# A change to a kernel

A Trainium2 kernel in raw Bass. Each change is traced through the code before it is run; then its result is given, and at the end why.

## The inputs

From the reference program:

~~~python
kernel_name = 'mk_adaln_d1_jaxref_r4_52f4b9'
_drawn_inputs = setup_inputs
def setup_inputs(seed: int=0):
    np.random.seed(seed)
    _w = jnp.asarray
    def _L0_attn_setup():
        import jax, jax.numpy as jnp
        import numpy as np
        EPS = 1e-15
        HEAD_DIM = 32
        PAD_VAL = 1.0
        key = jax.random.key(seed)
        k1, k2, k3, k4 = jax.random.split(key, 4)
        B, N, C = (2, 1024, 512)
        s = 1.0 / np.sqrt(C).astype(np.float32)
        x = jax.random.normal(k1, (B, N, C), jnp.float32)
        w_qkv = jax.random.normal(k2, (3 * C, C), jnp.float32) * s
        w_proj = jax.random.normal(k3, (C, C), jnp.float32) * s
        b_proj = jax.random.normal(k4, (C,), jnp.float32) * 0.01
        return {'x': x, 'w_qkv': w_qkv, 'w_proj': w_proj, 'b_proj': b_proj}
    _L0_attn_in = _L0_attn_setup()
    def _L0_ffn_setup():
        import jax, jax.numpy as jnp
        import numpy as np
        TOP_K = 2
        key = jax.random.key(seed)
        ks = jax.random.split(key, 4)
        G, S, F, E, H = (4, 512, 512, 8, 512)
        return {'x': jax.random.normal(ks[0], (G, S, F), dtype=jnp.float32), 'router_logits': jax.random.normal(ks[1], (F, E), dtype=jnp.float32) * 0.02, 'gating_einsum': jax.random.normal(ks[2], (E, 2, H, F), dtype=jnp.float32) * 0.02, 'linear': jax.random.normal(ks[3], (E, H, F), dtype=jnp.float32) * 0.02, 'per_expert_scale': jnp.ones((E,), dtype=jnp.float32), 'router_scale': jnp.ones((F,), dtype=jnp.float32)}
    _L0_ffn_in = _L0_ffn_setup()
    _L0_c = _w((lambda *s: np.random.randn(*s).astype(np.float32) * 0.05)(2, 512))
    _L0_wmod = _w((lambda *s: np.random.randn(*s).astype(np.float32) * 0.05)(512, 6 * 512) * 512 ** (-0.5))
    _d = {'L0_attn_x': _L0_attn_in['x'], 'L0_attn_w_qkv': _L0_attn_in['w_qkv'], 'L0_attn_w_proj': _L0_attn_in['w_proj'], 'L0_attn_b_proj': _L0_attn_in['b_proj'], 'L0_ffn_router_logits': _L0_ffn_in['router_logits'], 'L0_ffn_gating_einsum': _L0_ffn_in['gating_einsum'], 'L0_ffn_linear': _L0_ffn_in['linear'], 'L0_ffn_per_expert_scale': _L0_ffn_in['per_expert_scale'], 'L0_ffn_router_scale': _L0_ffn_in['router_scale'], 'L0_c': _L0_c, 'L0_wmod': _L0_wmod}
    _x0 = _d['L0_attn_x']
    _d['L0_attn_x'] = jax.random.normal(jax.random.fold_in(jax.random.key(seed), 1), (2, 4096, 512), dtype=_x0.dtype)
    del _x0
    return _d
def setup_inputs(seed=0):
    import zlib
    import numpy as np
    out = dict(_drawn_inputs(seed))
    spreads = {'L0_ffn_per_expert_scale': (1.0, 0.6), 'L0_ffn_router_scale': (1.0, 0.6)}
    factors = {'L0_attn_w_qkv': 8.0,
     'L0_attn_w_proj': 7.993,
     'L0_attn_b_proj': 8.0,
     'L0_ffn_router_logits': 6.807,
     'L0_ffn_gating_einsum': 5.853,
     'L0_ffn_linear': 5.858,
     'L0_c': 4.628,
     'L0_wmod': 4.646}
    for name, (base, spread) in spreads.items():
        noise = np.random.default_rng([zlib.crc32(name.encode()), seed]).standard_normal(out[name].shape)
        drawn = base * np.exp(spread * noise) if base else spread * noise
        out[name] = jnp.asarray(drawn.astype(out[name].dtype))
    for name, factor in factors.items():
        out[name] = (out[name] * factor).astype(out[name].dtype)
    return out
~~~

## The kernel

This version passes the check below. Parts that the changes do not touch are left out, as marked.

~~~python
from contextlib import ExitStack
import numpy as np
import concourse.bass as bass
from concourse import mybir
F32 = mybir.dt.float32
F32R = mybir.dt.float32r
BF16 = mybir.dt.bfloat16
I32 = mybir.dt.int32
U32 = mybir.dt.uint32
ALU = mybir.AluOpType
ACT = mybir.ActivationFunctionType
AX = mybir.AxisListType
P = 128
B, S, C = 2, 4096, 512
E, H = 8, 512
HEAD = 32
NT = B * S
FC = C // P
GT = 512
TPG = GT // P
NG = NT // GT
GPB = NG // B
HG = C // P
HEADS = C // HEAD
LN_EPS = 1e-5
DEN_EPS = 1e-15
RMS_EPS = 1e-6
VW = 132
EW = FC * 2 * H + (H // P) * C
DOWN = FC * 2 * H
QW = 1536
QPE = EW // QW
CAP = NT + P
ROW = 528
W_AT, TOK_AT = C, C + E
# ... lines 36 to 41 stand in the diff
    if isinstance(value, int) and value <= 0:
        return
    eng.wait_ge(sem, value)
class Steps:
    def __init__(self, eng, sem, each):
        self.eng, self.sem, self.each = eng, sem, each
    def begin(self, turn, missing=0):
        self.base, self.n, self.at = turn * self.each - missing, 0, {}
    def did(self, ins, name=None):
        self.n += 1
        self.at[name] = self.n
        ins.then_inc(self.sem, 1)
    def after(self, name, wait=at_least):
        wait(self.eng, self.sem, self.base + self.at[name])
    def settle(self, wait=at_least):
        wait(self.eng, self.sem, self.base + self.n)
    def end(self, missing=0):
        assert self.n == self.each - missing, (self.n, self.each)
def build(nc, x, c_t, wmod, wqkv, wproj, b_proj, r_w, r_scale, pes, moe_w, out):
    qd = nc.dram_tensor("q_rows", (NG * P, FC * GT), F32, kind="Internal").ap()
    wd = nc.dram_tensor("expert_split", (E * QPE * P, 2 * QW), F32, kind="Internal").ap()
    mod_d = nc.dram_tensor("mod_rows", (B, 6 * C), F32, kind="Internal").ap()
    xs = nc.dram_tensor("expert_rows", (E * CAP + P, ROW), F32, kind="Internal").ap()
    keep, ph1, ph2, ph3 = ExitStack(), ExitStack(), ExitStack(), ExitStack()
    def sb(stack, name, shape, dt, side=None):
        return stack.enter_context(nc.sbuf_tensor(name, shape, dt, side=side) if side else nc.sbuf_tensor(name, shape, dt))
    def sem(name):
        return keep.enter_context(nc.semaphore(name))
    bank = [keep.enter_context(nc.psum_tensor(f"bank{i}", [P, 512], F32)) for i in range(8)]
    ident = sb(keep, "ident", [P, P], F32)
    before = sb(keep, "before", [P, P], BF16)
# ... lines 73 to 78 left out
    item_no = sb(keep, "item_no", [P, ITEMS], F32)
# ... lines 80 to 84 left out
    kv = sb(keep, "kv", [P, B, HG, VW], F32)
# ... lines 86 to 90 left out
    tables = sb(keep, "tables", [P, 3, ITEMS], I32)
    padrow = sb(keep, "padrow", [P, ROW], F32)
    pad_to = sb(keep, "pad_to", [P, E], U32)
    wq = [sb(ph1, f"wq_{k}", [P, 3 * FC * C], F32R) for k in ("hi", "lo")]
    raw = sb(ph1, "raw", [P, 2, QW], F32)
    sp_hl = [sb(ph1, f"split_{k}", [P, QW], F32R) for k in ("hi", "lo")]
    xg = sb(ph1, "xg", [P, TPG, C], F32)
    hf = [sb(ph1, f"hf{i}", [P, FC, P], F32) for i in range(2)]
    h_t = [[sb(ph1, f"h_t{i}_{k}", [P, FC, GT], F32R) for k in ("hi", "lo")] for i in range(2)]
    k_sb = [sb(ph1, f"k_sb{i}", [P, C], F32) for i in range(2)]
    v_sb = [sb(ph1, f"v_sb{i}", [P, HG, VW], F32) for i in range(2)]
    qf = [sb(ph1, f"qf{i}", [P, FC, GT], F32) for i in range(2)]
    mod_stage = [sb(ph1, f"mod_stage{i}", [P, FC, C], F32) for i in range(3)]
    mod_stage = [*mod_stage[:2], *mod_stage, qf[1]]
    modbc_flat = modbc[:, :, :, :].rearrange("p b m n -> p (b m n)")
    mod_row = modbc_flat[0:B, 0:6 * C].rearrange("b (m n) -> b m n", m=6)
    mod_tmp = modbc_flat[0:B, 6 * C:7 * C]
    c_sb = sb(ph1, "c_sb", [P, FC * B], F32)
    c_exp = sb(ph1, "c_exp", [P, FC * B], F32)
    silu_c = sb(ph1, "silu_c", [P, FC * B], F32)
    st = sb(ph1, "st", [P, TPG, 6], F32)
    mv = sb(ph1, "mv", [P, TPG, 2], F32)
    ve = sb(ph1, "ve", [P, TPG], F32)
    lnv = sb(ph1, "lnv", [P, TPG], F32)
    y0 = sb(ph1, "y0", [P, TPG], F32)
# ... lines 116 to 125 stand in the diff
    sel = sb(ph2, "sel", [HEADS, C], F32R)
    den = sb(ph2, "den", [HEADS, GT], F32)
    rec0 = sb(ph2, "rec0", [HEADS, GT], F32)
    rec = sb(ph2, "rec", [HEADS, GT], F32)
    rec_hl = [sb(ph2, f"rec_{k}", [HEADS, GT], F32R) for k in ("hi", "lo")]
    onf = [sb(ph2, f"onf{i}", [P, GT], F32) for i in range(2)]
    x1 = sb(ph2, "x1", [P, TPG, C], F32)
    lnt = [sb(ph2, f"lnt{i}", [P, C], F32) for i in range(2)]
    rows = [sb(ph2, f"rows{i}", [P, TPG, ROW], F32) for i in range(2)]
    qb_spare = [rows[0][:, t, 0:C] for t in range(TPG)]
    h2t = sb(ph2, "h2t", [P, TPG, C], F32)
    sq_out = sb(ph2, "sq_out", [P, C], F32)
    lg_t = sb(ph2, "lg_t", [E, GT], F32)
    ss = sb(ph2, "ss", [P, TPG], F32)
    st2 = sb(ph2, "st2", [P, TPG, 6], F32)
    mv2 = sb(ph2, "mv2", [P, TPG, 2], F32)
    ve2, ln2, y2, na2, nb2, rstd2 = (sb(ph2, f"ln2_{i}", [P, TPG], F32) for i in range(6))
    ve3, ln3, y3, na3, nb3, rs3 = (sb(ph2, f"rms_{i}", [P, TPG], F32) for i in range(6))
    lg, mx, dl, ex, em, ip, wts, pos = (sb(ph2, f"route_{i}", [P, TPG, E], F32) for i in range(8))
    oh = sb(ph2, "oh", [P, 2, TPG, E], F32)
    chosen = sb(ph2, "chosen", [P, 2, TPG, E], F32)
    destf = sb(ph2, "destf", [P, 2, TPG], F32)
    ix = sb(ph2, "ix", [P, TPG, E], U32)
    ixf = sb(ph2, "ixf", [P, 2, TPG], F32)
    mkb = sb(ph2, "mkb", [P, TPG, E], BF16)
    se, rse, rn, rng, rrn = (sb(ph2, f"sum_{i}", [P, TPG], F32) for i in range(5))
    dest = [sb(ph2, f"dest{i}", [P, 2, TPG], U32) for i in range(2)]
    cnt, ntl, cend = (sb(ph2, f"cnt_{i}", [P, E], F32) for i in range(3))
    cnti = sb(ph2, "cnti", [P, E], I32)
    ntli = sb(ph2, "ntli", [P, E], I32)
    it_e, it_r, it_t, it_k = (sb(ph2, f"it_{i}", [P, ITEMS], F32) for i in range(4))
    ph2.close()
    wbuf = sb(ph3, "wbuf", [P, 2 * 2 * EW], F32R)
    xrow = [sb(ph3, f"xrow{i}", [P, ROW], F32) for i in range(RING)]
    x_t = [sb(ph3, f"x_t_{k}", [P, C], F32R) for k in ("hi", "lo")]
    act_t = [sb(ph3, f"act_t_{k}", [P, H], F32R) for k in ("hi", "lo")]
    gact = sb(ph3, "gact", [P, H], F32)
# ... lines 163 to 174 stand in the diff
    Y_B, H2_B, RB_B, D_B, R_B = bank[0:2], bank[2:4], bank[4:6], bank[6], bank[7]
    M_B = bank[2:6]
    XT_B, HT_B, G_B, U_B, O_B = bank[0], bank[1], bank[2], bank[3], bank[4]
    s_c, s_x, s_const = sem("c_loaded"), sem("x_loaded"), sem("const_loaded")
    s_raw, s_mod = [sem("raw_even"), sem("raw_odd")], [sem(f"wmod{m}_loaded") for m in range(6)]
    s_modst, s_modbc = sem("mod_stored"), sem("modbc_loaded")
    s_qst, s_wst, s_zst = sem("q_stored"), sem("split_stored"), sem("zero_stored")
    s_passed = sem("waits_passed")
    s_id, s_vset, s_cexp, s_silu, s_modpe, s_modrow, s_colpe, s_col = (
        sem("ident_ready"), sem("vector_setup"), sem("c_exp_ready"), sem("silu_ready"), sem("mod_product"),
        sem("mod_row_ready"), sem("mod_col_turned"), sem("mod_col_ready"))
    s_gab = sem("gab_ready")
    s_hi, s_lo, s_elo = sem("split_hi"), sem("qkv_split_lo"), sem("expert_split_lo")
    s_var, s_seed, s_z, s_ln = sem("var_ready"), sem("rstd_seed"), sem("z_ready"), sem("ln1_step")
# ... lines 189 to 196 left out
    s_den, s_dene, s_aden, s_rec0, s_recstep, s_rec, s_rechi, s_reclo, s_rb, s_on = (
# ... lines 198 to 202 left out
    s_lgp, s_lgt, s_lg = sem("logits_done"), sem("logits_taken"), sem("logits_turned")
    s_var3, s_seed3, s_aln3, s_ex, s_dl = sem("rms_ready"), sem("rms_seed"), sem("scalar_rms_step"), sem("exp_ready"), sem("logits_less_max")
    s_mk, s_rank, s_ranku = sem("mask_ready"), sem("rank_done"), sem("rank_taken")
    s_rowm, s_free, s_dest, s_scat = sem("row_numbers"), sem("rows_free"), sem("dest_ready"), sem("rows_scattered")
    s_it, s_pad0, s_pad, s_padi = sem("item_step"), sem("first_pads_scattered"), sem("pads_scattered"), sem("pad_rows_ready")
    s_w, s_xt, s_xthi, s_xtlo, s_meta = sem("weights_loaded"), sem("x_turned"), sem("x_hi_ready"), sem("x_lo_ready"), sem("meta_kept")
    s_xr = [sem(f"rows{i}_loaded") for i in range(RING)]
    s_g, s_u, s_ga, s_h, s_ht, s_hthi, s_htlo = sem("gate_done"), sem("up_done"), sem("gelu_ready"), sem("act_ready"), sem("act_turned"), sem("act_hi_ready"), sem("act_lo_ready")
    s_o, s_cur, s_gb0, s_gbr, s_or, s_add = sem("down_done"), sem("cur_ready"), sem("gb0_ready"), sem("gb_rows_step"), sem("out_rows_ready"), sem("rows_added")
    def wait_apart(eng, sem, value):
        at_least(eng, sem, value)
        if not isinstance(value, int):
            eng.sem_inc(s_passed, 1)
    def group_rows(t, g):
# ... lines 217 to 233 stand in the diff
    assert (ITEMS - 3) % RING == 0
    def batch_of(g):
        return g // GPB if isinstance(g, int) else (g >> 3) & 1
    assert GPB == 8
    def phase1_over(eng):
        eng.wait_ge(s_kv, 2 * NG)
        eng.wait_ge(s_qst, 16 * NG)
        eng.wait_ge(s_wst, 32 * E * QPE)
        eng.wait_ge(s_gab, B)
    def phase2_over(eng):
        eng.wait_ge(s_scat, SCAT * NG)
        eng.wait_ge(s_pad0, 16)
        eng.wait_ge(s_x1st, 16 * NG)
        eng.wait_ge(s_zst, 32)
        eng.wait_ge(s_it, ITEM_STEPS)
# ... lines 249 to 251 left out
    def _(sp):
# ... lines 253 to 269 left out
        def load_expert_raw(g, s):
# ... lines 271 to 274 left out
            sp.dma_start(raw[:, s, :], moe_w[bass.ds((2 * g + s) * P, P), :]).then_inc(s_raw[s], 16)
        def store_expert(g, s):
            sp.wait_ge(s_elo, 2 * g + s + 1)
            for k in range(2):
                sp.dma_start(wd[bass.ds((2 * g + s) * P, P), k * QW:(k + 1) * QW], f32(sp_hl[k][:, :])).then_inc(s_wst, 16)
# ... lines 280 to 286 left out
        def group1(g, par, last=False):
# ... lines 288 to 294 left out
            sp.dma_start(qd[bass.ds(g * P, P), :], qf[par][:, :, :].rearrange("p f t -> p (f t)")).then_inc(s_qst, 16)
# ... lines 296 to 300 left out
        with sp.Fori(1, (NG - 2) // 2) as j:
# ... lines 302 to 305 left out
        def load_q(g, par):
            wait_apart(sp, s_q2, 16 * g)
            wait_apart(sp, s_on, HG * (g - 1))
            sp.dma_start(qb[par][:, :, :].rearrange("p f t -> p (f t)"), qd[bass.ds(g * P, P), :]).then_inc(s_q2, 16)
        def load_x(g, par):
            wait_apart(sp, s_x2, 16 * g)
            sp.dma_start(xb[par][:, :, :], group_rows(x, g)).then_inc(s_x2, 16)
        load_q(0, 0)
        load_x(0, 0)
        load_q(1, 1)
        load_x(1, 1)
        sp.wait_ge(s_padi, 1)
        sp.dma_start(out[NT:NT + P, :], padrow[:, 0:C]).then_inc(s_zst, 16)
        sp.wait_ge(s_padi, 2)
        sp.dma_start(xs[E * CAP:E * CAP + P, :], padrow[:, :]).then_inc(s_zst, 16)
        def group2(g, par):
            more = has(g, 2)
            if more:
                load_q(g + 2, par)
            sp.wait_ge(s_x1, TPG * (g + 1))
# ... lines 326 to 339 stand in the diff
            if not isinstance(i, int) or i >= RING:
                sp.wait_ge(s_xt, i - RING + 1)
                wait_apart(sp, s_meta, i - RING + 1)
            r = sp.value_load(tables[0:1, 0, bass.ds(i, 1)], min_val=0, max_val=E * CAP)
            sp.dma_start(xrow[at][:, :], xs[bass.ds(r, P), :]).then_inc(s_xr[at], 16)
        def next_weights(i):
            e = sp.value_load(tables[0:1, 1, bass.ds(i, 1)], min_val=0, max_val=E - 1)
            e_after = sp.value_load(tables[0:1, 1, bass.ds(i + 1, 1)], min_val=0, max_val=E - 1)
            of_e = sp.value_load(tables[0:1, 2, bass.ds(i, 1)], min_val=0, max_val=ITEMS)
            def piece(q):
                wait_apart(sp, s_w, 16 * QPE * (e + 1))
                wait_apart(sp, s_o, i)
                nxt = sp.value_load(tables[0:1, 1, bass.ds(i, 1)], min_val=0, max_val=E - 2) + 1
                load_piece(nxt, nxt & 1, q)
            with sp.If(e > 0):
                with sp.If(e < E - 1):
                    with sp.If(of_e < 1):
                        for q in range(QPE // 2):
                            piece(q)
                        with sp.If(e_after > e):
                            for q in range(QPE // 2, QPE):
                                piece(q)
                    with sp.If(of_e > 0):
                        with sp.If(of_e < 2):
                            for q in range(QPE // 2, QPE):
# ... lines 365 to 367 left out
        for i in range(1, RING):
            load_rows(i, i)
        sp.wait_ge(s_w, 16 * QPE)
        for q in range(QPE):
            load_piece(1, 1, q)
        load_rows(RING, 0)
        def step(i, at):
            load_rows(i, at)
            next_weights(i - RING)
        first = RING + 1
        with sp.Fori(0, (ITEMS - first) // RING) as j:
            for u in range(RING):
                step(first + RING * j + u, (first + u) % RING)
        for i in range(ITEMS - (ITEMS - first) % RING, ITEMS):
            step(i, i % RING)
        for i in range(ITEMS - RING, ITEMS - 1):
            next_weights(i)
        sp.wait_ge(s_add, 16 * ITEMS)
    @block.gpsimd
    def _(pool):
# ... lines 388 to 398 left out
        pool.affine_select(out=blocks, in_=blocks, compare_op=ALU.is_ge, fill=0.0, base=0,
                           pattern=[[-HEAD, P // HEAD], [0, HEAD]], channel_multiplier=1).then_inc(s_id, 1)
        pool.wait_ge(s_id, 8)
        pool.affine_select(out=blocks, in_=blocks, compare_op=ALU.is_ge, fill=0.0, base=HEAD - 1,
                           pattern=[[HEAD, P // HEAD], [0, HEAD]], channel_multiplier=-1).then_inc(s_id, 1)
        pool.affine_select(out=inhead[:, :, :], in_=inhead[:, :, :], compare_op=ALU.is_ge, fill=0.0, base=0,
                           pattern=[[P, FC], [-HEAD, HEADS]], channel_multiplier=1).then_inc(s_id, 1)
        pool.wait_ge(s_id, 10)
        pool.affine_select(out=inhead[:, :, :], in_=inhead[:, :, :], compare_op=ALU.is_ge, fill=0.0, base=HEAD - 1,
# ... lines 408 to 412 left out
        pool.iota(item_no[:, :], [[1, ITEMS]], base=0, channel_multiplier=0, allow_small_or_imprecise_dtypes=True).then_inc(s_id, 1)
# ... lines 414 to 429 left out
        for b in range(B):
            pool.tensor_tensor(gab[:, b, :], modbc[:, b, 0, :], bproj[:, :], ALU.mult).then_inc(s_gab, 1)
        with pool.Fori(1, NG) as g:
# ... lines 433 to 438 left out
        pool.tensor_scalar(padrow[:, TOK_AT:TOK_AT + 1].bitcast(I32), lane[:, :], float(NT), None, ALU.add).then_inc(s_padi, 1)
        def add_bias(g, par):
            pool.wait_ge(s_x2, 16 * (g + 1))
            for t in range(TPG):
                b = batch_of(g)
                row = gab[:, b, :] if isinstance(b, int) else gab[:, bass.ds(b, 1), :].rearrange("p a n -> p (a n)")
                pool.tensor_tensor(xb[par][:, t, :], xb[par][:, t, :], row, ALU.add).then_inc(s_xb, 1)
        def low_on(g, par, j):
            pool.wait_ge(s_onhi, HG * g + j + 1)
            pool.tensor_tensor(on[par][1][:, j, :], onf[j % 2][:, :], f32(on[par][0][:, j, :]), ALU.subtract).then_inc(s_onlo, 1)
        pool.memset(sel_f[:, :], 1.0).then_inc(s_sel, 1)
        pool.wait_ge(s_sel, 1)
        pool.affine_select(out=sel_f[:, :], in_=sel_f[:, :], compare_op=ALU.is_ge, fill=0.0, base=0,
                           pattern=[[1, C]], channel_multiplier=-HEAD).then_inc(s_sel, 1)
        pool.wait_ge(s_sel, 2)
        pool.affine_select(out=sel_f[:, :], in_=sel_f[:, :], compare_op=ALU.is_ge, fill=0.0, base=HEAD - 1,
# ... lines 455 to 457 left out
        def number_rows(g, par):
# ... lines 459 to 462 left out
            pool.tensor_scalar(tok_no[:, :], tok_no[:, :], float(GT), None, ALU.add).then_inc(s_rowm, 1)
        def scatter(g, par):
            at_least(pool, s_scat, SCAT * g)
            pool.wait_ge(s_dest, g + 1)
            wait_apart(pool, s_rowm, 2 * g + 1)
            for t in range(TPG):
                for k in range(2):
                    pool.indirect_dma_start(out=xs, out_offset=bass.IndirectOffsetOnAxis(dest[par][:, k, t:t + 1], 0),
                                            in_=rows[par][:, t, :], in_offset=None).then_inc(s_scat, 16)
        def group2(g, par):
            if not isinstance(g, int) or g >= 2:
                pool.wait_ge(s_scat, SCAT * (g - 1))
# ... lines 475 to 480 left out
                low_on(g + 1, 1 - par, 3)
            if not isinstance(g, int) or g:
                scatter(g - 1, 1 - par)
            number_rows(g, par)
        add_bias(0, 0)
        for j in range(HG):
            low_on(0, 0, j)
        run_groups2(pool, group2)
        pool.wait_ge(s_padi, 3)
        def pad(e):
            return pool.indirect_dma_start(out=xs, out_offset=bass.IndirectOffsetOnAxis(pad_to[:, e:e + 1], 0),
                                           in_=padrow[:, :], in_offset=None)
        pad(0).then_inc(s_pad0, 16)
        scatter(NG - 1, 1)
# ... lines 495 to 508 stand in the diff
        act.preload_act_table_set("natural_log_exp_and_others")
        act.wait_ge(s_c, 16)
        act.activation(c_exp[:, :], c_sb[:, :], ACT.Exp, scale=-1.0).then_inc(s_cexp, 1)
        def split_hi(turn, half, dst):
            act.wait_ge(s_raw[half], 16 * (turn + 1))
            act.activation(dst, raw[:, half, :], ACT.Copy).then_inc(s_hi, 1)
        def expert_hi(g, s):
            at_least(act, s_wst, 32 * (2 * g + s))
            split_hi(FC // 2 + g, s, sp_hl[0][:, :])
        aln = Steps(act, s_aln, 1)
        def seed1(g):
            aln.begin(g)
            act.wait_ge(s_var, g + 1)
            aln.did(act.activation(lnv[:, :], ve[:, :], ACT.Ln))
# ... lines 523 to 535 left out
        def group1(g, par, last=False):
# ... lines 537 to 554 left out
        with act.Fori(1, (NG - 2) // 2) as j:
# ... lines 556 to 573 left out
        def rec_hi(g):
            act.wait_ge(s_rec, g + 1)
            at_least(act, s_rb, HG * g)
            act.activation(rec_hl[0][:, :], rec[:, :], ACT.Copy).then_inc(s_rechi, 1)
        def on_hi(g, par, j):
            act.wait_ge(s_on, HG * g + j + 1)
            at_least(act, s_y, TPG * (g - 1))
            act.activation(on[par][0][:, j, :], onf[j % 2][:, :], ACT.Copy).then_inc(s_onhi, 1)
# ... lines 582 to 595 left out
        def h2t_copy(g, t):
            act.wait_ge(s_h2t, TPG * g + t + 1)
            act.activation(h2t[:, t, :], H2_B[t % 2][:, :], ACT.Copy).then_inc(s_h2te, 1)
        def logits_out(g):
            act.wait_ge(s_lgp, g + 1)
            at_least(act, s_lg, g)
            act.activation(lg_t[:, :], D_B[0:E, :], ACT.Copy).then_inc(s_lgt, 1)
        def rms_seed(g):
            aln3.begin(g)
            act.wait_ge(s_var3, g + 1)
            aln3.did(act.activation(ln3[:, :], ve3[:, :], ACT.Ln))
            aln3.settle()
            act.activation(y3[:, :], ln3[:, :], ACT.Exp, scale=-0.5).then_inc(s_seed3, 1)
            aln3.end()
        def exps(g):
            act.wait_ge(s_dl, g + 1)
            act.activation(ex[:, :, :], dl[:, :, :], ACT.Exp).then_inc(s_ex, 1)
        def group2(g, par):
            before_it = not isinstance(g, int) or g > 0
            if before_it:
                rms_seed(g - 1)
# ... lines 617 to 636 stand in the diff
            if before_it:
                exps(g - 1)
            seed2(g, 1)
            if has(g, 2):
                den_out(g + 2)
            square(g, 2, par)
            square(g, 3, par)
        for b in range(B):
            for a in range(HG):
                act.wait_ge(s_mf, HG * b + a + 1)
                act.activation(kvp[0][:, b, a, :], qb_spare[a][:, :], ACT.Copy).then_inc(s_mhi, 1)
            if b == 0:
                den_out(0)
        rec_hi(0)
        den_out(1)
        for j in range(HG):
            on_hi(0, 0, j)
        run_groups2(act, group2)
        rms_seed(NG - 1)
        for t in range(TPG):
            h2t_copy(NG - 1, t)
        logits_out(NG - 1)
# ... lines 659 to 673 left out
        def gb_rows(i):
            act.wait_ge(s_cur, 2 * (i + 1))
            act.activation(gb0[:, :], modbc[:, 0, 3, :], ACT.Copy, scale=in_b0[:, 0:1]).then_inc(s_gb0, 1)
# ... lines 677 to 679 left out
        def item(i, at):
            gelu(i)
            act_hi(i - 1)
            if not isinstance(i, int) or i < ITEMS - 1:
                x_hi(i + 1)
            gb_rows(i - 1)
        run_items(act, item)
        act_hi(ITEMS - 1)
        gb_rows(ITEMS - 1)
    @block.vector
    def _(dve):
        tt, ts, stt = dve.tensor_tensor, dve.tensor_scalar, dve.scalar_tensor_tensor
# ... lines 692 to 699 left out
        setup.did(ts(c_exp[:, :], c_exp[:, :], 1.0, None, ALU.add))
# ... lines 701 to 703 left out
        tt(silu_c[:, :], c_sb[:, :], c_exp[:, :], ALU.mult).then_inc(s_silu, 1)
        lns = Steps(dve, s_ln, 2 * TPG + 3)
        def stats1(g):
# ... lines 707 to 714 left out
            ts(ve[:, :], mv[:, :, 1], LN_EPS, None, ALU.add).then_inc(s_var, 1)
            dve.wait_ge(s_seed, g + 1)
            newton(lns, y0[:, :], ve[:, :], nt1[:, :], nt2[:, :])
            for t in range(TPG):
                ts(xg[:, t, :], xg[:, t, :], mv[:, t, 0:1], nt2[:, t:t + 1], ALU.subtract, ALU.mult).then_inc(s_z, 1)
            lns.end()
        def newton(steps, y, v, a, res):
            steps.did(tt(a, y, y, ALU.mult))
            steps.settle()
            steps.did(stt(a, a, -0.5, v, ALU.mult, ALU.mult))
            steps.settle()
            steps.did(stt(res, a, 1.5, y, ALU.add, ALU.mult))
            steps.settle()
        def turn1(g, t, par):
            dve.wait_ge(s_T, TPG * g + t + 1)
            at_least(dve, s_hlo, TPG * g + t - 1)
            for f in range(FC):
                at = f * B + batch_of(g)
                last = ts(hf[t % 2][:, f, :], T_B[t % 2][:, f * P:(f + 1) * P], modcol[:, bass.ds(FC * B + at, 1)],
                          modcol[:, bass.ds(at, 1)], ALU.mult, ALU.add)
# ... lines 735 to 738 left out
        def split_lo(turn, half, hi, lo):
            dve.wait_ge(s_hi, 2 * turn + half + 1)
            dve.wait_ge(s_raw[half], 16 * (turn + 1))
            tt(lo, raw[:, half, :], f32(hi), ALU.subtract).then_inc(s_lo, 1)
        def mod_part(m):
# ... lines 744 to 747 left out
            elif m in (1, 4):
                ts(mod_row[:, m, :], src, 1.0, None, ALU.add).then_inc(s_modrow, 1)
            else:
                setup.did(ts(mod_tmp[:, :], src, 0.0, 2.0, ALU.is_ge, ALU.mult))
                setup.settle()
                setup.did(ts(mod_tmp[:, :], mod_tmp[:, :], -1.0, None, ALU.add))
                setup.settle()
                setup.did(tt(mod_row[:, m, :], src, mod_tmp[:, :], ALU.mult))
                setup.settle()
                stt(mod_row[:, m, :], mod_row[:, m, :], 0.25, mod_tmp[:, :], ALU.max, ALU.mult).then_inc(s_modrow, 1)
# ... lines 758 to 771 left out
        def group1(g, par, last=False):
            if not last:
                stats1(g + 1)
            for t in range(TPG):
# ... lines 776 to 779 left out
                dve.tensor_copy(v_sb[t % 2][:, :, 0:P], V_B[:, :].rearrange("p (a n) -> p a n", a=HG)).then_inc(s_ve, 1)
            dve.wait_ge(s_vk, TPG * (g + 1))
            dve.wait_ge(s_kv, NG + g)
            for a in range(2):
                b = batch_of(g)
                acc = (kv[:, b, 2 * a:2 * a + 2, 0:P + 1] if isinstance(b, int) else
                       kv[:, bass.ds(b, 1), 2 * a:2 * a + 2, 0:P + 1].rearrange("p b a n -> p (b a) n"))
# ... lines 787 to 793 left out
        with dve.Fori(1, (NG - 2) // 2) as j:
# ... lines 795 to 800 left out
        mask = headmask[:, :].unsqueeze(1).to_broadcast([P, HG, P])
        for b in range(B):
            tt(x1[:, b, :].rearrange("p (a n) -> p a n", a=HG), kv[:, b, :, 0:P], mask, ALU.mult).then_inc(s_kvm, 1)
        for b in range(B):
            tt(ksums[:, b, :, :], inhead[:, :, :], kv[:, b, :, P:P + 1].to_broadcast([P, HG, HEADS]), ALU.mult).then_inc(s_prep, 1)
        tt(rw[:, :, :], rw[:, :, :], rscale[:, :].unsqueeze(2).to_broadcast([P, FC, E]), ALU.mult).then_inc(s_prep, 1)
        def ksum_of(g):
# ... lines 808 to 811 left out
            dve.tensor_copy(ksum_now[:, :, :], ksums[:, b, :, :] if isinstance(b, int) else
                            ksums[:, bass.ds(b, 1), :, :].rearrange("p a f h -> p (a f) h")).then_inc(s_ksum, 1)
        rst = Steps(dve, s_recstep, 1)
        def recip(g):
# ... lines 816 to 818 left out
            rst.did(stt(den[:, :], den[:, :], -1.0, rec0[:, :], ALU.mult, ALU.mult))
            rst.settle()
            stt(rec[:, :], den[:, :], 2.0, rec0[:, :], ALU.add, ALU.mult).then_inc(s_rec, 1)
# ... lines 822 to 825 left out
        def divide(g, par, j):
            dve.wait_ge(s_rb, HG * g + j + 1)
            at_least(dve, s_onlo, HG * g + j - 1)
            tt(onf[j % 2][:, :], RB_B[j % 2][:, :], qb[par][:, j, :], ALU.mult).then_inc(s_on, 1)
        ksum_of(0)
        for b in range(B):
            for a in range(HG):
                dve.wait_ge(s_mp, HG * b + a + 1)
                at_least(dve, s_mlo, HG * (b - 1) + a + 1)
                tt(qb_spare[a][:, :], M_B[a][:, :], modbc[:, b, 0, :], ALU.mult).then_inc(s_mf, 1)
            for a in range(HG):
                dve.wait_ge(s_mhi, HG * b + a + 1)
# ... lines 838 to 847 left out
        def residual(g, t, par):
# ... lines 849 to 852 left out
            tt(x1[:, t, :], Y_B[t % 2][:, :], xb[par][:, t, :], ALU.add).then_inc(s_x1, 1)
# ... lines 854 to 861 left out
        def var2(half):
            h = halves(half)
            turn.after(f"moments{2 * half + 1}")
            ts(ve2[:, h], mv2[:, h, 1], LN_EPS, None, ALU.add).then_inc(s_var2, 1)
        def seed_squared(g, half):
            h = halves(half)
            dve.wait_ge(s_seed2, 2 * g + half + 1)
            turn.did(tt(na2[:, h], y2[:, h], y2[:, h], ALU.mult), f"yy{half}")
        def seed_error(half):
            h = halves(half)
            turn.after(f"yy{half}")
            turn.did(stt(na2[:, h], na2[:, h], -0.5, ve2[:, h], ALU.mult, ALU.mult), f"vyy{half}")
        def rstd2_of(half):
            h = halves(half)
            turn.after(f"vyy{half}")
            turn.did(stt(rstd2[:, h], na2[:, h], 1.5, y2[:, h], ALU.add, ALU.mult), f"rstd{half}")
        def mod_row_of(g, k):
            b = batch_of(g)
            return modbc[:, b, k, :] if isinstance(b, int) else modbc[:, bass.ds(b, 1), k, :].rearrange("p a n -> p (a n)")
        def centred(g, t):
# ... lines 882 to 884 left out
            turn.did(stt(lnt[t % 2][:, :], x1[:, t, :], mv2[:, t, 0:1], mod_row_of(g, 2), ALU.subtract, ALU.mult), f"centred{t}")
        def normed(g, t, par):
            if t == 0:
                dve.wait_ge(s_free, g + 1)
            turn.after(f"centred{t}")
            if t % 2 == 0:
                turn.after(f"rstd{t // 2}")
            stt(rows[par][:, t, 0:C], lnt[t % 2][:, :], rstd2[:, t:t + 1], mod_row_of(g, 1), ALU.mult, ALU.add).then_inc(s_h2, 1)
        def rms_var(g):
            dve.wait_ge(s_sq, TPG * (g + 1))
            ts(ve3[:, :], ss[:, :], 1.0 / C, RMS_EPS, ALU.mult, ALU.add).then_inc(s_var3, 1)
        def rms_seed_squared(g):
            dve.wait_ge(s_seed3, g + 1)
            turn.did(tt(na3[:, :], y3[:, :], y3[:, :], ALU.mult), "yy_rms")
        def rms_seed_error():
            turn.after("yy_rms")
            turn.did(stt(na3[:, :], na3[:, :], -0.5, ve3[:, :], ALU.mult, ALU.mult), "vyy_rms")
        def rms():
            turn.after("vyy_rms")
            turn.did(stt(rs3[:, :], na3[:, :], 1.5, y3[:, :], ALU.add, ALU.mult), "rms")
        def logits(g):
            dve.wait_ge(s_lg, g + 1)
            turn.after("rms")
            turn.did(stt(lg[:, :, :], R_B[:, 0:TPG * E].rearrange("p (t e) -> p t e", e=E), float(np.float32(C) ** np.float32(-0.5)),
                       per_row(rs3[:, :]), ALU.mult, ALU.mult), "logits")
# ... lines 910 to 934 left out
        def exp_chosen(g):
            dve.wait_ge(s_mk, g + 1)
            turn.did(tt(em[:, :, :], ex[:, :, :], mkb[:, :, :], ALU.mult), "exp_chosen")
# ... lines 938 to 940 left out
        def probs():
            turn.after("exp_sum_recip")
            turn.did(tt(ip[:, :, :], em[:, :, :], per_row(rse[:, :]), ALU.mult), "probs")
# ... lines 944 to 946 left out
        def scaled():
            turn.did(tt(wts[:, :, :], ip[:, :, :], per_expert(pes_bc[:, :]), ALU.mult), "scaled")
        def renorm_guard():
            turn.after("renorm")
            turn.did(stt(rng[:, :], rn[:, :], 0.0, rn[:, :], ALU.is_le, ALU.add), "guarded")
# ... lines 952 to 954 left out
        def weights(par):
            turn.after("renorm_recip")
            turn.did(tt(rows[par][:, :, W_AT:W_AT + E], wts[:, :, :], per_row(rrn[:, :]), ALU.mult), "weights")
# ... lines 958 to 963 left out
        def places_chosen():
            turn.after("places")
            turn.did(tt(chosen[:, :, :, :], pos[:, :, :].unsqueeze(1).to_broadcast([P, 2, TPG, E]), oh[:, :, :, :], ALU.mult), "chosen")
# ... lines 967 to 969 left out
        def destinations(par):
            turn.after("two_places")
            dve.tensor_copy(dest[par][:, :, :], destf[:, :, :]).then_inc(s_dest, 1)
        def group2(g, par):
            router = not isinstance(g, int) or g > 0
            last = not has(g, 1)
            turn.begin(g, ROUTE_STEPS if router else 0)
            if router:
# ... lines 978 to 983 left out
            if router:
                rms_seed_squared(g - 1)
            sums(g, 0)
            if router:
# ... lines 988 to 991 left out
            if router:
# ... lines 993 to 1006 left out
            normed(g, 0, par)
            moments(2)
            normed(g, 1, par)
            if router:
# ... lines 1011 to 1013 left out
            if router:
# ... lines 1015 to 1017 left out
            if router:
# ... lines 1019 to 1024 left out
            if router and not last:
                exp_sum(g - 1)
            sums(g, 3)
            if router and not last:
# ... lines 1029 to 1031 left out
            if router and not last:
                probs()
            var2(1)
            centred(g, 2)
            if router:
                places(g - 1)
            seed_squared(g, 1)
            if router and not last:
                renorm()
            centred(g, 3)
            seed_error(1)
            if router:
                places_chosen()
            if router and not last:
                renorm_guard()
                scaled()
            rstd2_of(1)
            if router:
# ... lines 1050 to 1065 stand in the diff
                recip(g + 2)
            turn.end(0 if router else ROUTE_STEPS)
        def finish_weights():
            exp_sum_recip()
            probs()
            renorm()
            scaled()
            renorm_guard()
            renorm_recip()
        rec_lo(0)
        for j in range(HG):
            divide(0, 0, j)
        recip(1)
        run_groups2(dve, group2)
        turn.begin(NG, ROUTE_STEPS)
# ... lines 1081 to 1094 left out
        weights(1)
# ... lines 1096 to 1099 left out
        destinations(1)
# ... lines 1101 to 1108 left out
        ts(pad_to[:, :], next_row[:, :], lane[:, 0:1], None, ALU.add).then_inc(s_padi, 1)
        step(tt(cnt[:, :], next_row[:, :], list_at[:, :], ALU.subtract))
        step(ts(cnti[:, :], cnt[:, :], 1.0, float(P - 1), ALU.max, ALU.add))
        step(ts(ntli[:, :], cnti[:, :], P.bit_length() - 1, None, ALU.arith_shift_right))
# ... lines 1113 to 1116 left out
        lies = [h2t[:, 0:2, :].rearrange("p a n -> p (a n)")[:, 0:ITEMS * (E - 1)].rearrange("p (i e) -> p i e", e=E - 1),
                h2t[:, 2:4, :].rearrange("p a n -> p (a n)")[:, 0:ITEMS * (E - 1)].rearrange("p (i e) -> p i e", e=E - 1)]
        def all_experts(ap):
            return ap[:, 0:E - 1].unsqueeze(1).to_broadcast([P, ITEMS, E - 1])
        step(tt(lies[0], item_no[:, :].unsqueeze(2).to_broadcast([P, ITEMS, E - 1]), all_experts(cend[:, :]), ALU.is_ge))
        its.did(dve.tensor_reduce(it_e[:, :], lies[0], AX.X, ALU.add))
        step(tt(lies[1], lies[0], all_experts(ntl[:, :]), ALU.mult))
        step(dve.tensor_reduce(it_t[:, :], lies[1], AX.X, ALU.add))
        step(tt(it_k[:, :], item_no[:, :], it_t[:, :], ALU.subtract))
        step(ts(it_r[:, :], it_e[:, :], float(CAP), -float(E * CAP), ALU.mult, ALU.add))
        step(stt(it_r[:, :], it_k[:, :], float(P), it_r[:, :], ALU.mult, ALU.add))
        step(stt(it_r[:, :], item_no[:, :], cend[:, E - 1:E], it_r[:, :], ALU.is_lt, ALU.mult))
        step(ts(tables[:, 0, :], it_r[:, :], float(E * CAP), None, ALU.add))
# ... lines 1130 to 1134 left out
            dve.wait_ge(s_xthi, i + 1)
            at_least(dve, s_u, i)
            tt(x_t[1][:, :], XT_B[:, :], f32(x_t[0][:, :]), ALU.subtract).then_inc(s_xtlo, 1)
        def keep_meta(i, at):
            dve.wait_ge(s_xr[at], 16 * ((i // RING if isinstance(i, int) else i >> 2) + 1))
            dve.tensor_copy(meta[at][:, :], xrow[at][:, W_AT:W_AT + META]).then_inc(s_meta, 1)
        def glu(i):
            dve.wait_ge(s_u, i + 1)
            dve.wait_ge(s_ga, i + 1)
            at_least(dve, s_ht, i)
            tt(hact[:, :], U_B[:, :], gact[:, :], ALU.mult).then_inc(s_h, 1)
        def act_lo(i):
            dve.wait_ge(s_hthi, i + 1)
            tt(act_t[1][:, :], HT_B[:, :], f32(act_t[0][:, :]), ALU.subtract).then_inc(s_htlo, 1)
        gbs = Steps(dve, s_gbr, 3)
# ... lines 1150 to 1168 stand in the diff
        glu(0)
        keep_meta(1, 1)
        x_lo(1)
        def item(i, at):
            act_lo(i - 1)
            glu(i)
            if not isinstance(i, int) or i < ITEMS - 1:
                keep_meta(i + 1, (at + 1) % RING)
                x_lo(i + 1)
            out_rows(i - 1, (at - 1) % RING)
        run_items(dve, item)
        act_lo(ITEMS - 1)
        out_rows(ITEMS - 1, (ITEMS - 1) % RING)
    @block.tensor
    def _(pe):
# ... lines 1184 to 1213 left out
        def kv_sums(g, t):
# ... lines 1215 to 1218 left out
            for a in range(HG):
# ... lines 1220 to 1222 left out
        def group1(g, par, last=False):
# ... lines 1224 to 1251 left out
        with pe.Fori(1, (NG - 2) // 2) as j:
# ... lines 1253 to 1256 left out
        def denominators(g, par):
# ... lines 1258 to 1261 left out
            for f in range(FC):
                last = mm(D_B[0:HEADS, :], ksum_now[:, f, :], qb[par][:, f, :], start=(f == 0), stop=(f == FC - 1))
            last.then_inc(s_den, 1)
        def spread(g, j):
            pe.wait_ge(s_reclo, g + 1)
            at_least(pe, s_on, HG * g + j - 1)
# ... lines 1268 to 1270 left out
        for b in range(B):
            pe.wait_ge(s_kvm, b + 1)
            for a in range(HG):
# ... lines 1274 to 1276 left out
        for b in range(B):
            pe.wait_ge(s_kvte, b + 1)
            for a in range(HG):
                at_least(pe, s_mf, HG * (b - 1) + a + 1)
                mm(M_B[a][:, :], h2t[:, b, a * P:(a + 1) * P], wproj_f[:, a, :], start=True, stop=True).then_inc(s_mp, 1)
        denominators(1, 1)
        pe.wait_ge(s_mf, B * HG)
        pe.wait_ge(s_sel, 4)
        for j in range(HG):
# ... lines 1286 to 1296 left out
        def project(g, par, t):
            b = batch_of(g)
            if t == 0:
                pe.wait_ge(s_onlo, HG * (g + 1))
            at_least(pe, s_x1, TPG * g + t - 1)
            product(Y_B[t % 2][:, :], 3, FC, lambda a, f: on[par][a][:, f, t * P:(t + 1) * P],
                    lambda k, f: kvp[k][:, b, f, :] if isinstance(b, int) else
                    kvp[k][:, bass.ds(b, 1), f, :].rearrange("p a n -> p (a n)")).then_inc(s_y, 1)
# ... lines 1305 to 1322 left out
        def group2(g, par):
            before_it = not isinstance(g, int) or g > 0
            project(g, par, 0)
            if before_it:
# ... lines 1327 to 1332 left out
            if before_it:
# ... lines 1334 to 1336 left out
            if before_it:
# ... lines 1338 to 1341 left out
            if before_it:
                turn_logits(g - 1)
            project(g, par, 3)
            if before_it:
# ... lines 1346 to 1348 left out
        run_groups2(pe, group2)
# ... lines 1350 to 1355 left out
        def expert_of(i):
            return pe.value_load(tables[0:1, 1, bass.ds(i, 1)], min_val=0, max_val=E - 1)
        def weights(e, at):
            base = pe.snap((e & 1) * (2 * EW), min_val=0, max_val=2 * EW)
            return lambda k, f: wbuf[:, bass.ds(base + (at(f) // QW * 2 * QW + k * QW + at(f) % QW), 512)]
        def turn_rows(i, at):
            pe.wait_ge(s_xr[at], 16 * ((i // RING if isinstance(i, int) else i >> 2) + 1))
            at_least(pe, s_xtlo, i)
            for f in range(FC):
                last = pe.transpose(XT_B[:, f * P:(f + 1) * P], xrow[at][:, f * P:(f + 1) * P], ident[:, :])
            last.then_inc(s_xt, 1)
        def gate(i, e):
            pe.wait_ge(s_xtlo, i + 1)
            pe.wait_ge(s_w, 16 * QPE * (e + 1))
            at_least(pe, s_ga, i)
            product(G_B[:, :], 3, FC, lambda a, f: x_t[a][:, f * P:(f + 1) * P], weights(e, lambda f: f * 2 * H)).then_inc(s_g, 1)
        def up(i, e):
            at_least(pe, s_h, i)
            product(U_B[:, :], 3, FC, lambda a, f: x_t[a][:, f * P:(f + 1) * P], weights(e, lambda f: f * 2 * H + H)).then_inc(s_u, 1)
# ... lines 1375 to 1380 left out
        def down(i, e):
            pe.wait_ge(s_htlo, i + 1)
            at_least(pe, s_or, i)
            product(O_B[:, :], 3, H // P, lambda a, f: act_t[a][:, f * P:(f + 1) * P], weights(e, lambda f: DOWN + f * C)).then_inc(s_o, 1)
# ... lines 1385 to 1389 left out
        def item(i, at):
            e, e_before = expert_of(i), expert_of(i - 1)
            gate(i, e)
            turn_act(i - 1)
            up(i, e)
            if not isinstance(i, int) or i < ITEMS - 1:
                turn_rows(i + 1, (at + 1) % RING)
            down(i - 1, e_before)
        run_items(pe, item)
        turn_act(ITEMS - 1)
        down(ITEMS - 1, expert_of(ITEMS - 1))
    ph3.close()
    keep.close()
def laid_out(i):
# ... lines 1404 to 1407 left out
    experts = np.ascontiguousarray(experts.reshape(E, P, QPE, QW).transpose(0, 2, 1, 3).reshape(E * QPE * P, QW))
# ... lines 1409 to 1420 left out
def kernel(**inputs):
# ... lines 1422 to 1429 left out
    return got.results[0]["out_rows"][:NT].reshape(B, S, C)
~~~

## The check

Each version is built for the chip and then run in the instruction-level simulator with its race detector on. The run must end, and the outputs must be finite and agree with the reference within bounds. A version can fail by a data race, a semaphore race, a deadlock, NaN or inf, wrong values, a read of memory that it has not written, or a refusal by the build. The simulator fills memory that was never written with NaN and refuses most reads of bytes that still belong to an earlier tile.

## Change 1, to the kernel above

~~~diff
--- before.py
+++ after.py
@@ -36,6 +36,7 @@
 META = 12
 ITEMS = (2 * NT + E * (P - 1)) // P
 RING = 4
+EARLY = 3
 SCAT = 16 * 2 * TPG
 PASSES = ((0, 0), (0, 1), (1, 0))
 def at_least(eng, sem, value):
@@ -116,10 +117,14 @@
     nt1 = sb(ph1, "nt1", [P, TPG], F32)
     nt2 = sb(ph1, "nt2", [P, TPG], F32)
     ph1.close()
+    def tile2(name, dt=F32R):
+        return sb(ph2, name, [P, FC, GT], dt)
+    on = [[tile2("on0_hi"), tile2("on0_lo")]]
+    qb = [tile2(f"qb{i}", F32) for i in range(2)]
+    xb = [sb(ph2, "xb0", [P, TPG, C], F32)]
     kvp = [sb(ph2, f"kvp_{k}", [P, B, FC, C], F32R) for k in ("hi", "lo")]
-    on = [[sb(ph2, f"on{i}_{k}", [P, FC, GT], F32R) for k in ("hi", "lo")] for i in range(2)]
-    xb = [sb(ph2, f"xb{i}", [P, TPG, C], F32) for i in range(2)]
-    qb = [sb(ph2, f"qb{i}", [P, FC, GT], F32) for i in range(2)]
+    on.append([tile2("on1_hi"), tile2("on1_lo")])
+    xb.append(sb(ph2, "xb1", [P, TPG, C], F32))
     ksums = sb(ph2, "ksums", [P, B, FC, HEADS], F32)
     ksum_now = sb(ph2, "ksum_now", [P, FC, HEADS], F32)
     sel_f = sb(ph2, "sel_f", [HEADS, C], F32)
@@ -163,12 +168,12 @@
     hact = sb(ph3, "hact", [P, H], F32)
     meta = [sb(ph3, f"meta{i}", [P, META], F32) for i in range(RING)]
     cur_w = sb(ph3, "cur_w", [P, 1], F32)
-    cur_tok = sb(ph3, "cur_tok", [P, 1], U32)
+    cur_tok = [sb(ph3, f"cur_tok{i}", [P, 1], U32) for i in range(2)]
     in_b1 = sb(ph3, "in_b1", [P, 1], F32)
     in_b0 = sb(ph3, "in_b0", [P, 1], F32)
     gb0 = sb(ph3, "gb0", [P, C], F32)
     gbr = sb(ph3, "gbr", [P, C], F32)
-    orow = sb(ph3, "orow", [P, C], F32)
+    orow = [sb(ph3, f"orow{i}", [P, C], F32) for i in range(2)]
     def f32(ap):
         return ap.bitcast(F32)
     T_B, Q_B, K_B, V_B, KV_B = bank[0:2], bank[2:4], bank[4], bank[5], bank[6:8]
@@ -217,17 +222,20 @@
         return t[bass.ds(g * GT, GT), :].rearrange("(t p) c -> p t c", p=P)
     def has(g, ahead):
         return not isinstance(g, int) or g + ahead < NG
-    def run_groups2(eng, group2):
+    def run_groups2(eng, group2, before_last=None):
         for g in range(3):
             group2(g, g % 2)
         with eng.Fori(1, (NG - 4) // 2) as j:
             group2(2 * j + 1, 1)
             group2(2 * j + 2, 0)
         for g in range(NG - 3, NG):
+            if before_last and g == NG - 1:
+                before_last()
             group2(g, g % 2)
     def run_items(eng, item):
-        item(1, 1)
-        with eng.Fori(0, (ITEMS - 3) // RING) as j:
+        for i in range(1, RING + 2):
+            item(i, i % RING)
+        with eng.Fori(1, (ITEMS - 3) // RING) as j:
             for u in range(RING):
                 item(RING * j + 2 + u, (2 + u) % RING)
         item(ITEMS - 1, (ITEMS - 1) % RING)
@@ -326,14 +334,15 @@
             sp.dma_start(group_rows(out, g), x1[:, :, :]).then_inc(s_x1st, 16)
             if more:
                 load_x(g + 2, par)
-        run_groups2(sp, group2)
         def load_piece(e, half, q):
             sp.dma_start(f32(wbuf[:, bass.ds(half * 2 * EW + q * 2 * QW, 2 * QW)]),
                          wd[bass.ds((e * QPE + q) * P, P), :]).then_inc(s_w, 16)
-        for q in range(QPE // 2):
-            load_piece(0, 0, q)
-        sp.wait_ge(s_scat, SCAT * (NG - 1))
-        for q in range(QPE // 2, QPE):
+        def early_weights():
+            sp.wait_ge(s_on, HG * NG)
+            for q in range(EARLY):
+                load_piece(0, 0, q)
+        run_groups2(sp, group2, before_last=early_weights)
+        for q in range(EARLY, QPE):
             load_piece(0, 0, q)
         phase2_over(sp)
         def load_rows(i, at):
@@ -495,14 +504,13 @@
         for e in range(1, E):
             pad(e).then_inc(s_pad, 16)
         phase2_over(pool)
-        def item(i):
+        def item(i, at):
             pool.wait_ge(s_or, i + 1)
             wait_apart(pool, s_add, 16 * i)
-            pool.indirect_dma_start(out=out, out_offset=bass.IndirectOffsetOnAxis(cur_tok[:, 0:1], 0), in_=orow[:, :],
+            pool.indirect_dma_start(out=out, out_offset=bass.IndirectOffsetOnAxis(cur_tok[at % 2][:, 0:1], 0), in_=orow[at % 2][:, :],
                                     in_offset=None, compute_op=ALU.add).then_inc(s_add, 16)
-        item(0)
-        with pool.Fori(1, ITEMS) as i:
-            item(i)
+        item(0, 0)
+        run_items(pool, item)
         pool.wait_ge(s_add, 16 * ITEMS)
     @block.scalar
     def _(act):
@@ -617,20 +625,17 @@
             if has(g, 1):
                 rec_hi(g + 1)
             if before_it:
-                h2t_copy(g - 1, 0)
-                h2t_copy(g - 1, 1)
+                for t in range(TPG):
+                    h2t_copy(g - 1, t)
             if has(g, 1):
                 on_hi(g + 1, 1 - par, 0)
             seed2(g, 0)
             if has(g, 1):
                 on_hi(g + 1, 1 - par, 1)
             if before_it:
-                h2t_copy(g - 1, 2)
-                h2t_copy(g - 1, 3)
+                logits_out(g - 1)
             square(g, 0, par)
             square(g, 1, par)
-            if before_it:
-                logits_out(g - 1)
             if has(g, 1):
                 on_hi(g + 1, 1 - par, 2)
                 on_hi(g + 1, 1 - par, 3)
@@ -1050,16 +1055,17 @@
                 two_places()
             if router and not last:
                 renorm_recip()
-            normed(g, 2, par)
             if router:
                 next_places()
+            if router and not last:
+                weights(1 - par)
+                destinations(1 - par)
+            normed(g, 2, par)
+            normed(g, 3, par)
             if router and last:
                 exp_sum(g - 1)
                 exp_chosen(g - 1)
-            normed(g, 3, par)
-            if router and last:
                 finish_weights()
-            if router:
                 weights(1 - par)
                 destinations(1 - par)
             if has(g, 2):
@@ -1150,19 +1156,20 @@
         def out_rows(i, at):
             gbs.begin(i)
             e = dve.value_load(tables[0:1, 1, bass.ds(i, 1)], min_val=0, max_val=E - 1)
-            at_least(dve, s_add, 16 * i)
+            at_least(dve, s_or, i)
+            at_least(dve, s_add, 16 * (i - 1))
             dve.wait_ge(s_meta, i + 1)
             gbs.did(dve.tensor_copy(cur_w[:, :], meta[at][:, bass.ds(e, 1)]))
-            gbs.did(dve.tensor_copy(cur_tok[:, :], meta[at][:, E:E + 1].bitcast(U32)))
+            gbs.did(dve.tensor_copy(cur_tok[at % 2][:, :], meta[at][:, E:E + 1].bitcast(U32)))
             gbs.settle()
-            ts(in_b0[:, :], cur_tok[:, :], float(S), None, ALU.is_lt).then_inc(s_cur, 1)
-            ts(in_b1[:, :], cur_tok[:, :], float(S), None, ALU.is_ge).then_inc(s_cur, 1)
+            ts(in_b0[:, :], cur_tok[at % 2][:, :], float(S), None, ALU.is_lt).then_inc(s_cur, 1)
+            ts(in_b1[:, :], cur_tok[at % 2][:, :], float(S), None, ALU.is_ge).then_inc(s_cur, 1)
             dve.wait_ge(s_cur, 2 * (i + 1))
             dve.wait_ge(s_gb0, i + 1)
             gbs.did(stt(gbr[:, :], modbc[:, 1, 3, :], in_b1[:, 0:1], gb0[:, :], ALU.mult, ALU.add))
             dve.wait_ge(s_o, i + 1)
             gbs.settle()
-            stt(orow[:, :], O_B[:, :], cur_w[:, 0:1], gbr[:, :], ALU.mult, ALU.mult).then_inc(s_or, 1)
+            stt(orow[at % 2][:, :], O_B[:, :], cur_w[:, 0:1], gbr[:, :], ALU.mult, ALU.mult).then_inc(s_or, 1)
             gbs.end()
         keep_meta(0, 0)
         x_lo(0)
~~~

### Trace

1. The diff, hunk by hunk.
- `EARLY = 3` is new.
- The ph2 order becomes on0_hi, on0_lo, qb0, qb1, xb0, kvp, on1, xb1.
- `cur_tok` and `orow` become pairs.
- `run_groups2` gains a hook before group NG-1. `run_items` peels items 1 to 5.
- SP loads three weight pieces before group 15 behind `s_on`, and the `s_scat` wait before the later pieces goes.
- Pool's `item` takes `at` and runs through `run_items`.
- Scalar copies all four h2t blocks and takes the logits earlier.
- Vector moves `weights` and `destinations` before `normed(g, 2)`, and moves the last group's tail after `normed(g, 3)`.
- `out_rows` waits on `s_or >= i` and `s_add >= 16*(i-1)`.

2. Layout numbers. NG = 16, EW = 6144, QW = 1536, QPE = 4. A piece is 2*1536*4 = 12288 bytes per partition, and wbuf is 98304. Each `tile2` and each xb is 8192 bytes; each kvp is 16384. The new offsets are on0_hi 0, on0_lo 8192, qb0 16384, qb1 24576, xb0 32768, kvp 40960 to 73728, on1 to 90112, xb1 to 98304. The old order also summed to 98304, so `ksums` and everything after it keeps its place.

3. What do the early pieces overwrite? Pieces 0 to 2 cover 0 to 36864: both on0 tiles, both qb, and blocks t = 0, 1 of xb0. SP issues them after its own `group2(14)`, which passed `sp.wait_ge(s_x1, TPG * (g + 1))` = 60. That count needs `residual(14, 3)`, which reads xb0 and the Y bank, so `project(14, 0, 3)` has finished reading on0. Group 15 uses on[1] and xb[1]. `has(14, 2)` is false, so no load refills qb0 or xb0.

4. Are qb0 and qb1 free? `sp.wait_ge(s_on, HG * NG)` = 64 is reached by `divide(15, 1, 3)`, the last Vector read of qb1. The PE read in `denominators(15)` feeds `s_den`, the reciprocal, the spread and then that divide. qb0's readers for group 14 are earlier in the same chain.

5. Can that wait hang? The divides of group 15 run in Vector's `group2(14)`. They need q of group 15, which SP loaded in its `group2(13)`. Nothing they need comes from SP after `group2(14)`, so 64 is reached.

6. Piece 3 covers 36864 to 49152, which is xb0 t = 2, 3 and the first half of kvp_hi. It is issued after SP's `group2(15)`, with `s_x1 >= 64`: every projection has read kvp. The removed `s_scat` wait protected nothing now lying in this range. The second half of wbuf is still loaded after `phase2_over(sp)`.

7. Weight counting: `s_w` gets 3*16 early and 16 later. The first gate waits for 64 = `16 * QPE * (e + 1)` with e = 0, and SP waits for 64 before expert 1's pieces. No wait uses an intermediate value of those four DMAs.

8. The moved ph2 tiles now lie over other ph1 tiles. qb and xb0 lie over wq (0 to 49152). kvp covers the end of wq, then raw and split up to 73728. on1 and xb1 lie over xg, hf and the start of h_t. `phase1_over` waits for all kv sums, q stores and split stores, whose producers finished reading wq, h_t, raw and xg. SP's call of it stands in unprinted lines.

9. `run_items` by hand. ITEMS = 17400//128 = 135, and (135-3)//4 = 33. Peeled items are 1 to 5 with slots 1, 2, 3, 0, 1. `Fori(1, 33)` starts at j = 1 with i = 6, slot 2, and ends at j = 32 with i = 133, slot 1. Then comes item 134, slot 2. No item is missed or repeated. At i = 5, `keep_meta(6, 2)` waits for 16*(6//4+1) = 32 on `s_xr[2]`, its second load.

10. Output pair, with i = 2. `out_rows(2, 2)` writes `orow[0]` and `cur_tok[0]`, last read by the DMA of item 0. `at_least(dve, s_add, 16 * (i - 1))` = 16 covers that. Could item 1's increments fill the count? Pool issues DMA 1 only after `s_add >= 16`, so no. In the middle at i = 70, slot 2, the wait is 1104, DMAs 0 to 68 complete, and the buffer was used by 68. At i = 134 the value is 16*133, covering item 132. Slot parity equals item parity because RING is 4. Accumulating DMAs remain one at a time, as the Trainium skill's "DMA: Bandwidth & Descriptors" page demands for accumulates into the same bytes.

11. The single buffers `cur_w`, `in_b0`, `in_b1`, `gb0` and `gbr` lose the old wait on item i-1's DMA. `at_least(dve, s_or, i)` takes its place: row i-1's final product completed, after reading cur_w and gbr and after `gbs.settle` for in_b1. Scalar's read of in_b0 completed before `s_gb0 >= i`, which Vector waited for in row i-1. Scalar writes gb0 for i only after `s_cur`, which follows the `s_or` wait. PE's O bank is still guarded by `at_least(pe, s_or, i)`.

12. Extra SBUF is about 2 KiB in ph3, whose tiles reach roughly 128 KB against a ph2 already above 150 KB. `orow[1]` lies on x1 and lnt bytes, used only after `phase2_over`, with `s_x1st` and `s_scat` complete.

13. Vector reordering. `weights` still calls `turn.after("renorm_recip")` and `destinations` `turn.after("two_places")`. The step totals per turn are unchanged, as `normed` counts on `s_h2`. Is `dest[1 - par]` free? `normed(g, 0)` already waited for `s_free >= g+1`, and Pool's visible `s_scat >= SCAT*(g-1)` at its group start covers groups up to g-2, including g-3; the `s_free` increment is unprinted. At g = 15, `exp_sum`, `exp_chosen`, `finish_weights`, `weights`, `destinations` keep their relative order.

14. Does earlier `s_dest` let Pool scatter unfinished rows? The rows are of group g-1, normed one turn earlier; the row-number wait on `s_rowm` is still there. The weights write directly precedes the dest copy in the same Vector stream, the pair unchanged in order.

15. Scalar reordering. Could `h2t_copy(g-1, 3)` before `on_hi(g+1, ..., 0)` close a cycle? Of the divides, PE's `spread(g+1, 3)` needs none after divide 1, and divide 1 needs `s_onlo` of the previous group. Divides 2 and 3 need on_hi of j = 0, 1. `project(g, 2)` needs `residual(g, 0)`. A cycle needs PE to place a late spread before turning block 3 while Vector's divide sits behind `seed2(g, 0)`. Those orders are in left-out lines, so this stays unproved.

16. `logits_out(g-1)` before the squares needs PE's logits, which need the four h2t copies already issued. The squares only wait longer. The D bank order is kept, as `den_out(g + 2)` still follows `logits_out(g - 1)`.

17. Weighing: no printed line yields a fault. The remaining hazard is a wait cycle through the hidden PE and Vector order of step 15. The riskiest new access is the early write of wbuf over on0 and xb0, closed by `sp.wait_ge(s_x1, TPG * (g + 1))` at g = 14 and by `s_on >= 64` for qb. The forecast is a pass.

Verdict before the run: it passes the check (chance of passing: 80 in 100).

### Result

The version passed the check.

## Why change 1 passed

A near version failed with a data race:

~~~text
RaceCondition: Single-core race (core 0)
WRITE(cur_w) without proper synchronization with prior op READ(cur_w) which is DVE instruction #1827, but this WRITE is only synchronized with DVE instructions through #1826.
[cut]
~~~

From that version to this one:

~~~diff
--- before.py
+++ after.py
@@ -234,6 +234,7 @@
             group2(g, g % 2)
     def run_items(eng, item):
-        item(1, 1)
-        with eng.Fori(0, (ITEMS - 3) // RING) as j:
+        for i in range(1, RING + 2):
+            item(i, i % RING)
+        with eng.Fori(1, (ITEMS - 3) // RING) as j:
             for u in range(RING):
                 item(RING * j + 2 + u, (2 + u) % RING)
@@ -1156,4 +1157,5 @@
             gbs.begin(i)
             e = dve.value_load(tables[0:1, 1, bass.ds(i, 1)], min_val=0, max_val=E - 1)
+            at_least(dve, s_or, i)
             at_least(dve, s_add, 16 * (i - 1))
             dve.wait_ge(s_meta, i + 1)
~~~

The likeliest break is `cur_w`, which stays single while `cur_tok` and `orow` become pairs. In the kernel before the change, `at_least(dve, s_add, 16 * i)` protected it. DMA i-1 is issued only after Pool's `pool.wait_ge(s_or, i + 1)` for item i-1, that is `s_or >= i`, so its completion implied that the product reading `cur_w` had finished.

The relaxed `at_least(dve, s_add, 16 * (i - 1))` reaches back only to item i-2. At i = 2 it waits for 16, which covers DMA 0 but says nothing about row 1's product. `at_least(dve, s_or, i)` supplies the missing order, since row i-1's last `stt` raises `s_or` to i when it completes. `gb0` and `gbr` are covered through the same wait, `in_b1` by the `gbs.settle()` of row i-1, and `in_b0` by that row's wait on `s_gb0`.

The near version lacks that line. Its message names a write of `cur_w` ordered only through DVE #1826 against a read at #1827, which is likely the `stt` into `orow` of the previous item. It also lacks the peeled items; neither edit was run alone, but only the wait creates this order.

The deciding rule comes from the message: an earlier read by a Vector instruction needs a wait or an explicit drain before Vector's overwrite. The Trainium skill's page "VectorE: DVE Perf Modes" shows such a need for read-after-write on VectorE. It gives no measurement for this write-after-read, so harm on the chip is not shown.

The trace in hindsight. The forecast was right. Step 11 decided it: it names `cur_w`, sees that the old wait on item i-1's DMA is gone, and closes it with `at_least(dve, s_or, i)`, which the near run confirms. Step 10 rightly covers the paired buffers: 16 at i = 2, 1104 at i = 70, 16*133 at i = 134. The offsets, the 135 items and the 32 trips recount correctly. Steps 5, 8, 13 and 15 rest partly on left-out lines; the pass settles step 15's doubt about a wait cycle for the simulator only. The trace did not say what the peeled items are for, and no run isolates them.

To carry over. When output buffers are doubled and the wait on their consumer is relaxed by one item, list every scratch tile left single that the old wait also protected. Find for each a wait that covers the previous item's last reader; when that reader is on the same engine, it still needs such a wait or an explicit drain.
